# Pipelining of the transpose, mixing and product stages in `relation_tables`, with a two-slot `turned` buffer

A Trainium2 kernel in raw Bass, reviewed for correctness before it was run.

## The reference

~~~python
import numpy as np
import jax
import jax.numpy as jnp
def _softmax(x, axis=-1):
    return jax.nn.softmax(x, axis=axis)
def _gelu(x):
    return jax.nn.gelu(x, approximate=True)
def _silu(x):
    return jax.nn.silu(x)
def _sigmoid(x):
    return jax.nn.sigmoid(x)
def _layernorm(x, axis=-1, eps=1e-05):
    m = jnp.mean(x, axis=axis, keepdims=True)
    v = jnp.var(x, axis=axis, keepdims=True)
    return (x - m) / jnp.sqrt(v + eps)
def _scatter_add(tgt, idx, src, axis=0):
    return tgt.at[idx].add(src)
def _segment_sum(src, seg, n):
    return jax.ops.segment_sum(src, seg, n)
kernel_name = 'mk_gnn_resnorm_d4_gnn_r16_e3bad9'
def setup_inputs(seed: int=0):
    np.random.seed(seed)
    _w = jnp.asarray
    def _rec_inputs():
        import jax
        import jax.numpy as jnp
        _gk = jax.random.key(seed)
        x = -0.0002117 + 1 * jax.random.normal(jax.random.fold_in(_gk, 1), (3125, 256), jnp.float32)
        src = jax.random.randint(jax.random.fold_in(_gk, 2), (100000,), 0, 3125, jnp.int32)
        dst = jax.random.randint(jax.random.fold_in(_gk, 3), (100000,), 0, 3125, jnp.int32)
        _o = jnp.argsort(dst, stable=True)
        src = src[_o]
        dst = dst[_o]
        edge_type_8 = jax.random.randint(jax.random.fold_in(_gk, 13), (100000,), 0, 8, jnp.int32)
        edge_weight = jax.random.uniform(jax.random.fold_in(_gk, 14), (100000,), jnp.float32, 0.0, 0.999998)
        edge_weight_n2 = jax.random.uniform(jax.random.fold_in(_gk, 15), (100000,), jnp.float32, 0.0, 0.999998)
        return (x, src, dst, edge_type_8, edge_weight, edge_weight_n2)
    x, src, dst, edge_type_8, edge_weight, edge_weight_n2 = _rec_inputs()
    def _L0_gnn_setup():
        import jax, jax.numpy as jnp
        import numpy as np
        N_NODES = 6250
        N_EDGES = 50000
        DIM = 256
        EPS = 1e-05
        key = jax.random.key(seed)
        ks = jax.random.split(key, 12)
        H = DIM
        s = 1.0 / np.sqrt(H)
        s2 = 1.0 / np.sqrt(2 * H)
        return {'feat': jax.random.normal(ks[0], (N_NODES, DIM), dtype=jnp.float32), 'src': jax.random.randint(ks[1], (N_EDGES,), 0, N_NODES, dtype=jnp.int32), 'dst': jax.random.randint(ks[2], (N_EDGES,), 0, N_NODES, dtype=jnp.int32), 'iw': jax.random.uniform(ks[3], (N_EDGES,), dtype=jnp.float32), 'ow': jax.random.uniform(ks[4], (N_EDGES,), dtype=jnp.float32), 'gamma': jnp.ones((DIM,), jnp.float32), 'beta': jnp.zeros((DIM,), jnp.float32), 'W_in': jax.random.uniform(ks[5], (H, H), jnp.float32, -s, s), 'b_in': jax.random.uniform(ks[6], (H,), jnp.float32, -s, s), 'W_out': jax.random.uniform(ks[7], (H, H), jnp.float32, -s, s), 'b_out': jax.random.uniform(ks[8], (H,), jnp.float32, -s, s), 'W_x2i': jax.random.uniform(ks[9], (2 * H, 2 * H), jnp.float32, -s2, s2), 'b_x2i': jax.random.uniform(ks[10], (2 * H,), jnp.float32, -s2, s2), 'W_h2h': jax.random.uniform(ks[11], (H, 2 * H), jnp.float32, -s, s)}
    _L0_gnn_all = _L0_gnn_setup()
    _L0_gnn_in = {k: v for k, v in _L0_gnn_all.items() if k in ('gamma', 'beta', 'W_in', 'b_in', 'W_out', 'b_out', 'W_x2i', 'b_x2i', 'W_h2h')}
    del _L0_gnn_all
    def _L1_gnn_setup():
        import jax, jax.numpy as jnp
        import numpy as np
        N_NODES = 1250
        N_EDGES = 20000
        IN_DIM = 256
        OUT_DIM = 256
        NUM_RELS = 8
        NUM_BASES = 4
        key = jax.random.key(seed)
        k = jax.random.split(key, 7)
        return {'h': jax.random.normal(k[0], (N_NODES, IN_DIM), dtype=jnp.float32), 'basis': jax.random.normal(k[1], (NUM_BASES, IN_DIM, OUT_DIM), dtype=jnp.float32) * (6.0 / (IN_DIM + OUT_DIM)) ** 0.5, 'w_comp': jax.random.normal(k[2], (NUM_RELS, NUM_BASES), dtype=jnp.float32), 'bias': jax.random.normal(k[3], (OUT_DIM,), dtype=jnp.float32) * 0.01, 'src': jax.random.randint(k[4], (N_EDGES,), 0, N_NODES, dtype=jnp.int32), 'dst': jax.random.randint(k[5], (N_EDGES,), 0, N_NODES, dtype=jnp.int32), 'etype': jax.random.randint(k[6], (N_EDGES,), 0, NUM_RELS, dtype=jnp.int32)}
    _L1_gnn_all = _L1_gnn_setup()
    _L1_gnn_in = {k: v for k, v in _L1_gnn_all.items() if k in ('basis', 'w_comp', 'bias')}
    del _L1_gnn_all
    def _L2_gnn_setup():
        import jax, jax.numpy as jnp
        import numpy as np
        C = 1.0
        SQC = 1.0
        MIN_NORM = 1e-15
        PROJ_EPS = 0.004
        def _norm(x):
            return jnp.clip(jnp.linalg.norm(x, axis=-1, keepdims=True), MIN_NORM)
        def logmap0(x):
            n = _norm(x)
            return jnp.arctanh(jnp.minimum(SQC * n, 1.0 - 1e-07)) * x / (SQC * n)
        def expmap0(u):
            n = _norm(u)
            return jnp.tanh(SQC * n) * u / (SQC * n)
        def proj(x):
            n = _norm(x)
            maxn = (1.0 - PROJ_EPS) / SQC
            return jnp.where(n > maxn, x / n * maxn, x)
        def mobius_add(x, y):
            x2 = jnp.sum(x * x, -1, keepdims=True)
            y2 = jnp.sum(y * y, -1, keepdims=True)
            xy = jnp.sum(x * y, -1, keepdims=True)
            num = (1.0 + 2.0 * C * xy + C * y2) * x + (1.0 - C * x2) * y
            den = 1.0 + 2.0 * C * xy + C * C * x2 * y2
            return num / jnp.clip(den, MIN_NORM)
        N, E, DIN, H, DH = (3125, 50000, 256, 4, 64)
        key = jax.random.key(seed)
        k1, k2, k3, k4, k5, k6, k7 = jax.random.split(key, 7)
        x = proj(0.01 * jax.random.normal(k1, (N, DIN), jnp.float32))
        src = jax.random.randint(k2, (E,), 0, N)
        off = jax.random.randint(k3, (E,), 1, N)
        dst = (src + off) % N
        edge_index = jnp.stack([src, dst]).astype(jnp.int64)
        glorot = float(np.sqrt(2.0 / (DIN + H * DH)))
        W = glorot * jax.random.normal(k4, (H * DH, DIN), jnp.float32)
        b_lin = 0.01 * jax.random.normal(k5, (H * DH,), jnp.float32)
        ga = float(np.sqrt(6.0 / (1 + 2 * DH)))
        att = jax.random.uniform(k6, (H, 2 * DH), jnp.float32, -ga, ga)
        b_conv = jnp.zeros((H * DH,), jnp.float32)
        return {'x': x, 'edge_index': edge_index, 'W': W, 'b_lin': b_lin, 'att': att, 'b_conv': b_conv}
    _L2_gnn_all = _L2_gnn_setup()
    _L2_gnn_in = {k: v for k, v in _L2_gnn_all.items() if k in ('W', 'b_lin', 'att', 'b_conv')}
    del _L2_gnn_all
    def _L3_gnn_setup():
        import jax, jax.numpy as jnp
        import numpy as np
        N_NODES = 3125
        N_EDGES = 50000
        D_IN = 256
        D_OUT = 256
        N_REL = 8
        key = jax.random.key(seed)
        k_x, k_ei, k_et, k_w = jax.random.split(key, 4)
        x = jax.random.normal(k_x, (N_NODES, D_IN), dtype=jnp.float32)
        edge_index = jax.random.randint(k_ei, (2, N_EDGES), 0, N_NODES, dtype=jnp.int32)
        edge_type = jax.random.randint(k_et, (N_EDGES,), 0, N_REL, dtype=jnp.int32)
        limit = float(np.sqrt(6.0 / (D_IN + D_OUT)))
        weight = jax.random.uniform(k_w, (N_REL, D_IN, D_OUT), dtype=jnp.float32, minval=-limit, maxval=limit)
        bias = jnp.zeros((D_OUT,), dtype=jnp.float32)
        return {'x': x, 'edge_index': edge_index, 'edge_type': edge_type, 'weight': weight, 'bias': bias}
    _L3_gnn_all = _L3_gnn_setup()
    _L3_gnn_in = {k: v for k, v in _L3_gnn_all.items() if k in ('weight', 'bias')}
    del _L3_gnn_all
    return {'x': x, 'src': src, 'dst': dst, 'edge_type_8': edge_type_8, 'edge_weight': edge_weight, 'edge_weight_n2': edge_weight_n2, 'L0_gnn_gamma': _L0_gnn_in['gamma'], 'L0_gnn_beta': _L0_gnn_in['beta'], 'L0_gnn_W_in': _L0_gnn_in['W_in'], 'L0_gnn_b_in': _L0_gnn_in['b_in'], 'L0_gnn_W_out': _L0_gnn_in['W_out'], 'L0_gnn_b_out': _L0_gnn_in['b_out'], 'L0_gnn_W_x2i': _L0_gnn_in['W_x2i'], 'L0_gnn_b_x2i': _L0_gnn_in['b_x2i'], 'L0_gnn_W_h2h': _L0_gnn_in['W_h2h'], 'L1_gnn_basis': _L1_gnn_in['basis'], 'L1_gnn_w_comp': _L1_gnn_in['w_comp'], 'L1_gnn_bias': _L1_gnn_in['bias'], 'L2_gnn_W': _L2_gnn_in['W'], 'L2_gnn_b_lin': _L2_gnn_in['b_lin'], 'L2_gnn_att': _L2_gnn_in['att'], 'L2_gnn_b_conv': _L2_gnn_in['b_conv'], 'L3_gnn_weight': _L3_gnn_in['weight'], 'L3_gnn_bias': _L3_gnn_in['bias']}
def reference(x, src, dst, edge_type_8, edge_weight, edge_weight_n2, L0_gnn_gamma, L0_gnn_beta, L0_gnn_W_in, L0_gnn_b_in, L0_gnn_W_out, L0_gnn_b_out, L0_gnn_W_x2i, L0_gnn_b_x2i, L0_gnn_W_h2h, L1_gnn_basis, L1_gnn_w_comp, L1_gnn_bias, L2_gnn_W, L2_gnn_b_lin, L2_gnn_att, L2_gnn_b_conv, L3_gnn_weight, L3_gnn_bias):
    import jax
    import jax.numpy as jnp
    def _L0_gnn_ref(feat, src, dst, iw, ow, gamma, beta, W_in, b_in, W_out, b_out, W_x2i, b_x2i, W_h2h):
        import jax, jax.numpy as jnp
        import numpy as np
        N_NODES = 6250
        N_EDGES = 50000
        DIM = 256
        EPS = 1e-05
        N = feat.shape[0]
        num_steps = 1
        mean = jnp.mean(feat, axis=0)
        var = jnp.var(feat, axis=0)
        h = (feat - mean) * jax.lax.rsqrt(var + EPS) * gamma + beta
        for _ in range(num_steps):
            feat_in = h @ W_in + b_in
            feat_out = h @ W_out + b_out
            a_in = jax.ops.segment_sum(feat_in[src] * iw[:, None], dst, num_segments=N)
            a_out = jax.ops.segment_sum(feat_out[dst] * ow[:, None], src, num_segments=N)
            a = jnp.concatenate((a_in, a_out), axis=1)
            xi = a @ W_x2i + b_x2i
            hh = h @ W_h2h
            i_i, i_n = jnp.split(xi, 2, axis=1)
            h_i, h_n = jnp.split(hh, 2, axis=1)
            input_gate = jax.nn.sigmoid(i_i + h_i)
            new_gate = jnp.tanh(i_n + h_n)
            h = new_gate + input_gate * (h - new_gate)
        return h
    def _L1_gnn_ref(h, basis, w_comp, bias, src, dst, etype):
        import jax, jax.numpy as jnp
        import numpy as np
        N_NODES = 1250
        N_EDGES = 20000
        IN_DIM = 256
        OUT_DIM = 256
        NUM_RELS = 8
        NUM_BASES = 4
        in_dim, out_dim = (h.shape[1], basis.shape[2])
        num_rels = w_comp.shape[0]
        wr = basis.reshape(in_dim, NUM_BASES, out_dim)
        weight = jnp.einsum('rb,ibo->iro', w_comp, wr)
        weight = weight.reshape(num_rels, in_dim, out_dim)
        t = jnp.einsum('nd,rdo->rno', h, weight)
        msg = t[etype, src]
        agg = jax.ops.segment_sum(msg, dst, num_segments=h.shape[0])
        return jax.nn.relu(agg + bias)
    def _L2_gnn_ref(x, edge_index, W, b_lin, att, b_conv):
        import jax, jax.numpy as jnp
        import numpy as np
        C = 1.0
        SQC = 1.0
        MIN_NORM = 1e-15
        PROJ_EPS = 0.004
        def _norm(x):
            return jnp.clip(jnp.linalg.norm(x, axis=-1, keepdims=True), MIN_NORM)
        def logmap0(x):
            n = _norm(x)
            return jnp.arctanh(jnp.minimum(SQC * n, 1.0 - 1e-07)) * x / (SQC * n)
        def expmap0(u):
            n = _norm(u)
            return jnp.tanh(SQC * n) * u / (SQC * n)
        def proj(x):
            n = _norm(x)
            maxn = (1.0 - PROJ_EPS) / SQC
            return jnp.where(n > maxn, x / n * maxn, x)
        def mobius_add(x, y):
            x2 = jnp.sum(x * x, -1, keepdims=True)
            y2 = jnp.sum(y * y, -1, keepdims=True)
            xy = jnp.sum(x * y, -1, keepdims=True)
            num = (1.0 + 2.0 * C * xy + C * y2) * x + (1.0 - C * x2) * y
            den = 1.0 + 2.0 * C * xy + C * C * x2 * y2
            return num / jnp.clip(den, MIN_NORM)
        N, E, DIN, H, DH = (3125, 50000, 256, 4, 64)
        n = x.shape[0]
        xh = proj(expmap0(logmap0(x) @ W.T))
        hb = proj(expmap0(b_lin[None, :]))
        xh = proj(mobius_add(xh, hb))
        loop = jnp.arange(n)
        src = jnp.concatenate([edge_index[0], loop])
        dst = jnp.concatenate([edge_index[1], loop])
        logx = logmap0(xh).reshape(H, n, DH)
        s_i = jnp.einsum('hnd,hd->nh', logx, att[:, :DH])
        s_j = jnp.einsum('hnd,hd->nh', logx, att[:, DH:])
        alpha = jax.nn.leaky_relu(s_i[dst] + s_j[src], 0.2)
        m = jax.ops.segment_max(alpha, dst, num_segments=n)
        a = jnp.exp(alpha - m[dst])
        ssum = jax.ops.segment_sum(a, dst, num_segments=n)
        a = a / jnp.clip(ssum[dst], MIN_NORM)
        xj = jnp.take(logx, src, axis=1).transpose(1, 0, 2)
        out = jax.ops.segment_sum(xj * a[:, :, None], dst, num_segments=n)
        out = out.transpose(1, 0, 2).reshape(n, H * DH) + b_conv
        out = jax.nn.relu(out)
        return proj(expmap0(out))
    def _L3_gnn_ref(x, edge_index, edge_type, weight, bias):
        import jax, jax.numpy as jnp
        import numpy as np
        N_NODES = 3125
        N_EDGES = 50000
        D_IN = 256
        D_OUT = 256
        N_REL = 8
        num_nodes = x.shape[0]
        row, col = (edge_index[0], edge_index[1])
        xt = jnp.einsum('ni,rio->rno', x, weight)
        messages = xt[edge_type, col]
        out = jax.ops.segment_sum(messages, row, num_segments=num_nodes)
        return jax.nn.relu(out + bias)
    edge_index = jnp.stack([src, dst])
    x = _layernorm(x + _L0_gnn_ref(x, src, dst, edge_weight, edge_weight_n2, L0_gnn_gamma, L0_gnn_beta, L0_gnn_W_in, L0_gnn_b_in, L0_gnn_W_out, L0_gnn_b_out, L0_gnn_W_x2i, L0_gnn_b_x2i, L0_gnn_W_h2h), axis=-1)
    x = _layernorm(x + _L1_gnn_ref(x, L1_gnn_basis, L1_gnn_w_comp, L1_gnn_bias, src, dst, edge_type_8), axis=-1)
    x = _layernorm(x + _L2_gnn_ref(x, edge_index, L2_gnn_W, L2_gnn_b_lin, L2_gnn_att, L2_gnn_b_conv), axis=-1)
    x = _layernorm(x + _L3_gnn_ref(x, edge_index, edge_type_8, L3_gnn_weight, L3_gnn_bias), axis=-1)
    return x
_drawn_inputs = setup_inputs
def setup_inputs(seed=0):
    import zlib
    import numpy as np
    out = dict(_drawn_inputs(seed))
    spreads = {'L0_gnn_gamma': (1.0, 0.2),
     'L0_gnn_beta': (0.0, 0.1),
     'L2_gnn_b_conv': (0.0, 0.1),
     'L3_gnn_bias': (0.0, 0.435)}
    factors = {'L1_gnn_bias': 55.709, 'L2_gnn_b_lin': 64.0, 'L2_gnn_att': 8.0}
    for name, (base, spread) in spreads.items():
        noise = np.random.default_rng([zlib.crc32(name.encode()), seed]).standard_normal(out[name].shape)
        drawn = base * np.exp(spread * noise) if base else spread * noise
        out[name] = jnp.asarray(drawn.astype(out[name].dtype))
    for name, factor in factors.items():
        out[name] = (out[name] * factor).astype(out[name].dtype)
    return out
~~~

## The kernel before

This version passed the check below.

Parts that the change does not touch are left out, as marked.

~~~python
from contextlib import ExitStack
import numpy as np
import concourse.bass as bass
from concourse import mybir
F32 = mybir.dt.float32
BF16 = mybir.dt.bfloat16
I32 = mybir.dt.int32
I16 = mybir.dt.int16
ALU = mybir.AluOpType
ACT = mybir.ActivationFunctionType
AX = mybir.AxisListType
P = 128
N = 3125
E = 100000
D = 256
R = 8
NB = 4
H = 4
DH = D // H
T = -(-N // P)
NP = T * P
LAST = N - (T - 1) * P
BUCKETS = T + 1
GRP = 4
RING = 4
BODY = GRP * RING
EC = -(-E // (P * BODY)) * BODY
EH = EC // 2
PAIRS = -(-E // (2 * P)) + T
CH = -(-2 * PAIRS // BODY) * BODY
CHP = -(-(P * EC + BUCKETS * (2 * P - 1)) // (2 * P)) * 2 + GRP
LOOPS = CH // BODY
EPS = 1e-5
MAXN = 1.0 - 0.004
LARGEST = float(np.float32(1.0 - 1e-7))
STEP = 2.0 ** 100
# ... lines 37 to 55 left out
class Mem:
# ... lines 57 to 63 left out
    def sb(self, name, shape, dt=F32):
        return self.ctx.enter_context(self.nc.sbuf_tensor(f"{self.tag}_{name}", shape, dt))
    def ps(self, name, shape, dt=F32):
        return self.ctx.enter_context(self.nc.psum_tensor(f"{self.tag}_{name}", shape, dt))
    def sem(self, name):
        self.sems.append(self.nc.alloc_semaphore(f"{self.tag}_{name}"))
# ... lines 70 to 97 left out
def sort_edges(nc, g, a, h_dram):
    src, dst, etype, w_in, w_out = (a[n] for n in ("src", "dst", "edge_type_8", "edge_weight", "edge_weight_n2"))
    rec_dram = [nc.dram_tensor(f"records_by_{k}", (P * CHP, 4), F32) for k in ("dst", "src")]
    with ExitStack() as ctx:
# ... lines 102 to 170 left out
        def _(dve):
# ... lines 172 to 183 left out
            for k in range(2):
# ... lines 185 to 196 left out
                c.wait()
                with dve.Fori(0, BUCKETS) as b:
                    c.enter(b, 8)
                    nc.vector.tensor_scalar(hot[:], tile_no[:], g.iota[:, bass.ds(b, 1)], None,
                                            ALU.is_equal).then_inc(hot_ready, 1)
                    dve.wait_ge(ranked, b + (1 + BUCKETS * k))
                    for h in range(2):
                        c.step(nc.vector.tensor_tensor_scan(
                            running[:, h * EH:(h + 1) * EH], total[:, h, 0:EH], zeros[:],
                            base[:] if h == 0 else running[:, EH - 1:EH], ALU.add, ALU.max))
                        c.wait()
                    c.step(nc.vector.tensor_tensor(rank[:].rearrange("p (h c) -> p h c", h=2),
# ... lines 209 to 247 left out
            dve.sem_inc(h_ready, 1)
        @block.tensor
        def _(pe):
            for k in range(2):
                with pe.Fori(0, BUCKETS) as b:
                    pe.wait_ge(hot_ready, b + (1 + BUCKETS * k))
                    for h in range(2):
                        nc.tensor.matmul(before[:, h, 0:EH], g.minus_upto[:], hot[:, h * EH:(h + 1) * EH],
                                         start=True, stop=True)
                    for h in range(2):
                        last = nc.tensor.matmul(total[:, h, 0:EH], g.ones_b[:], hot[:, h * EH:(h + 1) * EH],
                                                start=True, stop=True)
                    last.then_inc(ranked, 1)
            pe.wait_ge(x_in, 64)
            for t in range(T):
                last = nc.tensor.matmul(p_mean[:, 0, 0:D], g.ones_f[:], g.x[:, t, :], start=t == 0, stop=t == T - 1)
            last.then_inc(summed, 1)
            pe.wait_ge(masked, 2)
            pe.wait_ge(squared, 1)
            for t in range(T):
                last = nc.tensor.matmul(p_mean[:, 1, 0:D], ones_last[:] if t == T - 1 else g.ones_f[:],
                                        g.tmp[:, t, :], start=t == 0, stop=t == T - 1)
            last.then_inc(summed, 1)
        @block.scalar
        def _(act):
            def stage(k, at, r):
                s = slice(r * GRP, (r + 1) * GRP)
                nc.scalar.copy(ring_place[:, s], place[k][:, bass.ds(at, GRP)])
                nc.scalar.copy(ring_rec[:, s, :], records[k][:, bass.ds(at, GRP), :]).then_inc(staged, 1)
            for k in range(2):
                act.wait_ge(placed, k + 1)
                if k:
                    roots.root(act, rstd[:], var[:])
                for r in range(RING):
                    if k:
                        act.wait_ge(landed[r], 16 * GRP * steps)
                    stage(k, r * GRP, r)
                with act.Fori(1, steps) as i:
                    for r in range(RING):
                        act.wait_ge(landed[r], i * (16 * GRP) + 16 * GRP * steps * k)
                        stage(k, i * BODY + r * GRP, r)
        @block.gpsimd
        def _(pool):
# ... lines 291 to 295 left out
            for k in range(2):
                with pool.Fori(0, steps) as i:
                    for r in range(RING):
                        pool.wait_ge(staged, i * RING + (r + 1 + RING * steps * k))
# ... lines 300 to 303 left out
def aggregate(nc, g, tag, k, table, words, word, acc, weighted, ones_column):
    width = words + ones_column
    with ExitStack() as ctx:
# ... lines 307 to 321 left out
        def _(act):
            def stage(at, r):
                nc.scalar.copy(ring_row[:, r * GRP:(r + 1) * GRP],
                               g.rec[k][:, bass.ds(at, GRP), word]).then_inc(staged, 1)
            for r in range(RING):
                stage(r * GRP, r)
            with act.Fori(1, LOOPS) as i:
                for r in range(RING):
                    act.wait_ge(summed, i * RING + (r + 1 - RING))
                    stage(i * BODY + r * GRP, r)
        @block.gpsimd
        def _(pool):
            if ones_column:
                nc.gpsimd.memset(rows[:, :, words:width], 1.0).then_inc(ready, 1)
            with pool.Fori(0, LOOPS) as i:
                for r in range(RING):
                    pool.wait_ge(staged, i * RING + (r + 1))
                    pool.sem_inc(tick, 1)
                    for j in range(r * GRP, (r + 1) * GRP):
                        pool.indirect_dma_start(rows[:, j, 0:words], None, table, bass.IndirectOffsetOnAxis(
                            ap=ring_row[:, j:j + 1], axis=0)).then_inc(landed[r], 16)
        @block.tensor
        def _(pe):
            if ones_column:
                pe.wait_ge(ready, 1)
            with pe.Fori(0, LOOPS) as i:
                for r in range(RING):
                    pe.wait_ge(landed[r], i * (16 * GRP) + 16 * GRP)
                    pe.wait_ge(hot_ready, i * RING + (r + 1))
                    pe.wait_ge(psum_free, i * RING + (r + 1))
                    for q in range(GRP):
                        j = r * GRP + q
                        last = nc.tensor.matmul(sums[:, 2 * r + q // 2, 0:width], hot[:, j, :], rows[:, j, :],
                                                start=q % 2 == 0, stop=q % 2 == 1)
                    last.then_inc(summed, 1)
        @block.vector
        def _(dve):
            def build(at, r):
                for q in range(GRP):
                    last = nc.vector.tensor_scalar(
                        hot[:, r * GRP + q, :], g.iota[:, 0:P], g.rec[k][:, bass.ds(at + q, 1), 2],
                        g.rec[k][:, bass.ds(at + q, 1), 3] if weighted else None,
                        ALU.is_equal, ALU.mult if weighted else ALU.bypass)
                last.then_inc(hot_ready, 1)
            dve.sem_inc(psum_free, RING)
            build(0, 0)
            with dve.Fori(0, LOOPS) as i:
                tiles = tiles_of(nc, mybir.EngineType.DVE, g.pair_tile[k], i * (BODY // 2), BODY // 2)
                for r in range(RING):
# ... lines 371 to 420 left out
def in_pairs(eng, count, body):
    with eng.Fori(0, count // 2) as u:
        body(u * 2, 0)
        body(u * 2 + 1, 1)
    if count % 2:
        body(count - 1, (count - 1) % 2)
def in_turns(eng, body):
    body(0)
    with eng.Fori(1, LOOPS - 1) as i:
        body(i)
    body(LOOPS - 1)
# ... lines 432 to 441 left out
def normalise(nc, g, ln, dve, c, v):
    stats, mean, var, tmp = ln.stats, ln.mean, ln.var, ln.tmp
    with dve.Fori(0, T) as t:
        c.enter(t, 1)
        c.step(nc.vector.bn_stats(stats[:, bass.ds(t, 1), :].rearrange("p t s -> p (t s)"),
# ... lines 447 to 460 left out
def gated_update(nc, g, a):
    with ExitStack() as ctx:
# ... lines 463 to 472 left out
        side = m.sb("side", [P, 2, 3])
        turned = m.sb("turned", [P, 2, 6, P])
        side_t = m.sb("side_t", [3, 2, P])
        gate = m.sb("gate", [P, 2, 2, D])
        tmp = m.sb("tmp", [P, D])
        roots, ln = Roots(nc, m), NormTiles(m)
        p_w = m.ps("p_w", [P, 512])
        p_t = m.ps("p_t", [P, 2, 8, P])
        p_g = m.ps("p_g", [P, 2, 512])
        cleared, loaded, product, copied, staged, turn, back, gates, acted, vec, done = (m.sem(n) for n in (
            "cleared", "loaded", "product", "copied", "staged", "turn", "back", "gates", "acted", "vec", "done"))
        block = ctx.enter_context(nc.Block())
        @block.sync
        def _(sp):
# ... lines 487 to 495 left out
            sp.dma_start(b_x[:], a["L0_gnn_b_x2i"].rearrange("(a d) -> a d", a=1)).then_inc(loaded, 16)
        @block.tensor
        def _(pe):
            pe.wait_ge(loaded, 144)
            for n in range(2):
                for i in range(2):
                    if n + i:
                        pe.wait_ge(copied, 2 * n + i)
                    for s in range(2):
                        last = nc.tensor.matmul(p_w[:], w_first[:, n, s, i * P:(i + 1) * P], w_x[:, 2 * n + s, :],
                                                start=s == 0, stop=s == 1)
                    last.then_inc(product, 1)
            for s in range(4):
                nc.tensor.matmul(p_g[0:3, 0, :], b_cols[:, s, :], w_x[:, s, :], start=s == 0, stop=False)
            nc.tensor.matmul(p_g[0:3, 0, :], unit[:], b_x[:], start=False, stop=True).then_inc(product, 1)
            pe.wait_ge(copied, 5)
            def transposes(t, b):
                pe.wait_ge(staged, t * 4 + 4)
                for s in range(6):
                    nc.tensor.transpose(p_t[:, b, s, :], tile[:, b, s // 2, (s % 2) * P:(s % 2 + 1) * P], g.ident[:])
                nc.tensor.transpose(p_t[0:3, b, 6, :], side[:, b, :], g.ident[:]).then_inc(turn, 1)
            def products(t, b):
                pe.wait_ge(back, t * 3 + 3)
                pe.wait_ge(acted, t + 1)
                for s in range(6):
                    nc.tensor.matmul(p_g[:, b, :], turned[:, b, s, :], w_all[:, s, :], start=s == 0, stop=False)
                nc.tensor.matmul(p_g[:, b, :], side_t[:, b, :], b_all[:], start=False, stop=True).then_inc(gates, 1)
            def step(t, b):
                transposes(t + 1, 1 - b)
# ... lines 525 to 529 left out
        def _(act):
            act.sem_inc(acted, 2)
            def stage(t, b):
                nc.scalar.copy(tile[:, b, 0, :], g.acc[:, bass.ds(t, 1), 0:D].rearrange("p t d -> p (t d)")).then_inc(staged, 1)
                nc.scalar.copy(tile[:, b, 1, :], g.acc2[:, bass.ds(t, 1), 0:D].rearrange("p t d -> p (t d)")).then_inc(staged, 1)
            def back_of(t, b):
                act.wait_ge(turn, t + 1)
                nc.scalar.copy(turned[:, b, 0:4, :], p_t[:, b, 0:4, :]).then_inc(back, 1)
            def tanhs(t, b):
                act.wait_ge(gates, t + 1)
# ... lines 540 to 555 left out
        def _(dve):
# ... lines 557 to 563 left out
            v.did(nc.vector.tensor_copy(sides[:, :, 1], g.acc2[:, 0:T, D]))
            dve.sem_inc(done, 2)
            for s in range(4):
                dve.wait_ge(product, s + 1)
                nc.vector.tensor_copy(w_all[:, s, :], p_w[:]).then_inc(copied, 1)
            dve.wait_ge(product, 5)
            nc.vector.tensor_copy(b_all[:], p_g[0:3, 0, :]).then_inc(copied, 1)
            def stage(t, b):
                nc.vector.tensor_copy(side[:, b, :], sides[:, bass.ds(t, 1), :].rearrange("p t d -> p (t d)")).then_inc(staged, 1)
                nc.vector.tensor_copy(tile[:, b, 2, :], g.h[:, bass.ds(t, 1), :].rearrange("p t d -> p (t d)")).then_inc(staged, 1)
            def back_of(t, b):
                dve.wait_ge(turn, t + 1)
                nc.vector.tensor_copy(side_t[:, b, :], p_t[0:3, b, 6, :]).then_inc(back, 1)
                nc.vector.tensor_copy(turned[:, b, 4:6, :], p_t[:, b, 4:6, :]).then_inc(back, 1)
            def update(t, b):
                c.enter(t, 5)
                x = g.x[:, bass.ds(t, 1), :].rearrange("p t d -> p (t d)")
                dve.wait_ge(acted, t + 3)
                v.tt(tmp[:], g.h[:, bass.ds(t, 1), :].rearrange("p t d -> p (t d)"), gate[:, b, 1, :], ALU.subtract)
                v.ts(gate[:, b, 0, :], gate[:, b, 0, :], 0.5, ALU.mult, 0.5, ALU.add)
                v.tt(tmp[:], tmp[:], gate[:, b, 0, :], ALU.mult)
                v.tt(tmp[:], tmp[:], gate[:, b, 1, :], ALU.add)
                v.tt(x, x, tmp[:], ALU.add)
                dve.sem_inc(done, 1)
            def step(t, b):
                back_of(t + 1, 1 - b)
                stage(t + 2, b)
                update(t, b)
            stage(0, 0)
            back_of(0, 0)
            stage(1, 1)
            in_pairs(dve, T - 2, step)
            back_of(T - 1, (T - 1) % 2)
            update(T - 2, (T - 2) % 2)
            update(T - 1, (T - 1) % 2)
            c.leave(T)
            normalise(nc, g, ln, dve, c, v)
def relation_tables(nc, g, a, tag, t_dram, relational):
    parts = 2 if relational else 1
    with ExitStack() as ctx:
        m = Mem(nc, ctx, tag)
        w = m.sb("w", [P, parts, R, D])
        mix = m.sb("mix", [P, 2, P])
        comp = m.sb("comp", [P, NB])
        tile = m.sb("tile", [P, D])
        turned = m.sb("turned", [P, 2, P])
        mixed = m.sb("mixed", [P, P])
        table = m.sb("table", [P, 2, R, D])
        p_t = m.ps("p_t", [P, 2, P])
        p_m = m.ps("p_m", [P, P])
        p_o = m.ps("p_o", [P, 4, 2, D])
        loaded, made, staged, turn, back, mixing, unmixed, product, low_out, high_out = (m.sem(n) for n in (
            "loaded", "made", "staged", "turn", "back", "mixing", "unmixed", "product", "low_out", "high_out"))
        stored = [m.sem(f"stored_{q}") for q in range(2)]
        loads = 16 * (2 if relational else 1 + P // R)
        block = ctx.enter_context(nc.Block())
        @block.sync
        def _(sp):
            if relational:
                for s in range(2):
                    sp.dma_start(w[:, s, :, :], a["L3_gnn_weight"][:, s * P:(s + 1) * P, :]
                                 .rearrange("r p o -> p r o")).then_inc(loaded, 16)
            else:
                sp.dma_start(w[:, 0, :, :], a["L1_gnn_basis"].rearrange("b i o -> (b i) o")
                             .rearrange("(r p) o -> p r o", p=P)).then_inc(loaded, 16)
                for n in range(P // R):
                    sp.dma_start(comp[n * R:(n + 1) * R, :], a["L1_gnn_w_comp"]).then_inc(loaded, 16)
            def store(t, q):
                sp.wait_ge(low_out, t + 2)
                sp.wait_ge(high_out, t + 2)
                sp.dma_start(t_dram.ap()[bass.ds(t * (P * R), P * R), :].rearrange("(p r) d -> p (r d)", r=R),
                             table[:, q, :, :].rearrange("p r d -> p (r d)")).then_inc(stored[q], 16)
            with sp.Fori(0, T // 2) as t:
                for q in range(2):
                    store(t * 2 + q, q)
            store(T - 1, 0)
            sp.wait_ge(stored[0], 16 * (T // 2 + 1))
            sp.wait_ge(stored[1], 16 * (T // 2))
        @block.gpsimd
        def _(pool):
            if not relational:
                pool.wait_ge(loaded, loads)
                for s in range(2):
                    nc.gpsimd.tensor_copy(mix[:, s, :].rearrange("p (j b) -> p j b", b=NB),
                                          comp[:].unsqueeze(1).broadcast_to([P, P // NB, NB])).then_inc(made, 1)
                pool.wait_ge(made, 2)
                for s in range(2):
                    v = mix[:, s, :].rearrange("p (j b) -> p j b", b=NB)
                    nc.gpsimd.affine_select(out=v, in_=v, compare_op=ALU.is_ge, fill=0.0, base=P * s,
                                            pattern=[[-R, P // NB], [0, NB]], channel_multiplier=1).then_inc(made, 1)
                pool.wait_ge(made, 4)
                for s in range(2):
                    v = mix[:, s, :].rearrange("p (j b) -> p j b", b=NB)
                    nc.gpsimd.affine_select(out=v, in_=v, compare_op=ALU.is_ge, fill=0.0, base=R - 1 - P * s,
                                            pattern=[[R, P // NB], [0, NB]], channel_multiplier=-1).then_inc(made, 1)
        @block.tensor
        def _(pe):
            pe.wait_ge(loaded, loads)
            if not relational:
                pe.wait_ge(made, 6)
            with pe.Fori(0, T) as t:
                pe.wait_ge(staged, t + 1)
                for s in range(2):
                    last = nc.tensor.transpose(p_t[:, s, :], tile[:, s * P:(s + 1) * P], g.ident[:])
                last.then_inc(turn, 1)
                pe.wait_ge(back, t + 1)
                if not relational:
                    for s in range(2):
                        last = nc.tensor.matmul(p_m[:], mix[:, s, :], turned[:, s, :], start=s == 0, stop=s == 1)
                    last.then_inc(mixing, 1)
                    pe.wait_ge(unmixed, t + 1)
                pe.wait_ge(low_out, t + 1)
                pe.wait_ge(high_out, t + 1)
                for q in range(4):
                    for s in range(parts):
                        last = nc.tensor.matmul(p_o[:, q, :, :], turned[:, s, :] if relational else mixed[:],
                                                w[:, s, 2 * q:2 * q + 2, :], start=s == 0, stop=s == parts - 1)
                    if q % 2:
                        last.then_inc(product, 1)
        @block.scalar
        def _(act):
            act.sem_inc(low_out, 1)
            def tile_work(t, q, refill):
                act.wait_ge(turn, t + 1)
                nc.scalar.copy(turned[:], p_t[:]).then_inc(back, 1)
                act.wait_ge(product, t * 2 + 1)
                if refill is not None:
                    act.wait_ge(stored[q], refill)
                nc.scalar.copy(table[:, q, 0:4, :], p_o[:, 0:2, :, :].rearrange("p a b d -> p (a b) d")
                               ).then_inc(low_out, 1)
            for q in range(2):
                tile_work(q, q, None)
            with act.Fori(1, T // 2) as i:
                for q in range(2):
                    tile_work(i * 2 + q, q, i * 16)
            tile_work(T - 1, 0, 16 * (T // 2))
        @block.vector
        def _(dve):
            dve.sem_inc(high_out, 1)
            nc.vector.memset(g.acc[:], 0.0)
            nc.vector.tensor_copy(tile[:], g.x[:, 0, :]).then_inc(staged, 1)
            def tile_work(t, q, refill, more):
                if not relational:
                    dve.wait_ge(mixing, t + 1)
                    nc.vector.tensor_copy(mixed[:], p_m[:]).then_inc(unmixed, 1)
                if more:
                    dve.wait_ge(turn, t + 1)
                    nc.vector.tensor_copy(tile[:], g.x[:, bass.ds(t + 1, 1), :].rearrange("p t d -> p (t d)")
                                          ).then_inc(staged, 1)
                dve.wait_ge(product, t * 2 + 2)
                if refill is not None:
                    dve.wait_ge(stored[q], refill)
                nc.vector.tensor_copy(table[:, q, 4:8, :], p_o[:, 2:4, :, :].rearrange("p a b d -> p (a b) d")
                                      ).then_inc(high_out, 1)
            for q in range(2):
                tile_work(q, q, None, True)
            with dve.Fori(1, T // 2) as i:
                for q in range(2):
                    tile_work(i * 2 + q, q, i * 16, True)
            tile_work(T - 1, 0, 16 * (T // 2), False)
def relu_update(nc, g, tag, bias_ap, after=None, out=None):
    with ExitStack() as ctx:
        m = Mem(nc, ctx, tag)
        bias = m.sb("bias", [P, D])
        loaded, vec, ready, stored = m.sem("loaded"), m.sem("vec"), m.sem("ready"), m.sem("stored")
        roots, ln = Roots(nc, m), NormTiles(m)
        block = ctx.enter_context(nc.Block())
        @block.scalar
        def _(act):
            roots.root(act, ln.root[:], ln.var[:])
        @block.sync
        def _(sp):
            sp.dma_start(bias[:], row_of_all(bias_ap)).then_inc(loaded, 16)
            if out is not None:
                sp.wait_ge(ready, 1)
                sp.dma_start(out[0:(T - 1) * P, :].rearrange("(t p) d -> p t d", p=P), g.x[:, 0:T - 1, :]
                             ).then_inc(stored, 16)
                sp.dma_start(out[(T - 1) * P:N, :], g.x[0:LAST, T - 1, :]).then_inc(stored, 16)
                sp.wait_ge(stored, 32)
        @block.vector
        def _(dve):
# ... lines 745 to 753 left out
def hyperbolic_prepare(nc, g, a, lx_dram, msg_dram, sj_dram):
    with ExitStack() as ctx:
# ... lines 756 to 759 left out
        tile = m.sb("tile", [P, D])
        turned = m.sb("turned", [P, 2, P])
        p_t = m.ps("p_t", [P, 4, P])
        p_w = m.ps("p_w", [P, 512])
        loaded, staged, turn, back, product, copied, vec, logs, lx_out, lx_in, scored, tables, thrown, tanhs, lns = (
            m.sem(n) for n in ("loaded", "staged", "turn", "back", "product", "copied", "vec", "logs", "lx_out",
                               "lx_in", "scored", "tables", "thrown", "tanhs", "lns"))
        logs_of = {n: m.sem(f"log_of_{n}") for n in "xur"}
# ... lines 768 to 775 left out
        def _(sp):
# ... lines 777 to 793 left out
            sp.wait_ge(tables, 48)
        @block.tensor
        def _(pe):
            pe.wait_ge(loaded, 48)
            with pe.Fori(0, T) as t:
                pe.wait_ge(staged, t + 1)
                for q in range(2):
                    last = nc.tensor.transpose(p_t[:, q, :], tile[:, q * P:(q + 1) * P], g.ident[:])
                last.then_inc(turn, 1)
                pe.wait_ge(back, t + 1)
                pe.wait_ge(copied, t + 1)
                for q in range(2):
                    last = nc.tensor.matmul(p_w[:, 0:D], turned[:, q, :], w[:, q, :], start=q == 0, stop=q == 1)
                last.then_inc(product, 1)
        @block.scalar
        def _(act):
            act.sem_inc(copied, 1)
            with act.Fori(0, T) as t:
                act.wait_ge(turn, t + 1)
                nc.scalar.copy(turned[:], p_t[:, 0:2, :]).then_inc(back, 1)
                act.wait_ge(product, t + 1)
                nc.scalar.copy(y[:, bass.ds(t, 1), :].rearrange("p t d -> p (t d)"), p_w[:, 0:D]).then_inc(copied, 1)
            roots.root(act, b["nb"][:], b["bb"][:])
            roots.root(act, s["nx"][:], s["xx"][:])
# ... lines 818 to 828 left out
        def _(dve):
            c = Count(dve, vec)
            v = Vector(nc, dve, c, roots)
            nc.vector.tensor_copy(tile[:], g.x[:, 0, :]).then_inc(staged, 1)
            with dve.Fori(1, T) as t:
                dve.wait_ge(turn, t)
                nc.vector.tensor_copy(tile[:], g.x[:, bass.ds(t, 1), :].rearrange("p t d -> p (t d)")
# ... lines 836 to 861 left out
            S = {n: t[:] for n, t in s.items()}
# ... lines 863 to 931 left out
def neighbour_max(nc, g, sj_dram):
    PER = GRP * H
    with ExitStack() as ctx:
# ... lines 935 to 942 left out
        rest = m.sb("rest", [P, (T + 1) * 2 * H])
        p_t = m.ps("p_t", [P, 2, H, P])
        staged, tick, taken, vec, copied, turn, reduced, placed, away_ready = (m.sem(n) for n in (
            "staged", "tick", "taken", "vec", "copied", "turn", "reduced", "placed", "away_ready"))
# ... lines 947 to 950 left out
        def _(act):
            def stage(at, r):
                nc.scalar.copy(ring_row[:, r * GRP:(r + 1) * GRP],
                               g.rec[0][:, bass.ds(at, GRP), 0]).then_inc(staged, 1)
            act.wait_ge(placed, 1)
# ... lines 956 to 960 left out
            for r in range(RING):
                stage(r * GRP, r)
                distance(r * GRP, r)
            with act.Fori(1, LOOPS) as i:
                for r in range(RING):
                    act.wait_ge(taken, i * (RING * PER) + (r + 1 - RING) * PER)
# ... lines 967 to 969 left out
            act.sem_inc(turn, 1)
            with act.Fori(0, T) as t:
                act.wait_ge(turn, t + 1)
                nc.scalar.copy(four[:].rearrange("p h n -> p (h n)"),
                               low[:, bass.ds(t, 1), :, :].rearrange("p t h n -> p (t h n)")).then_inc(copied, 1)
        @block.gpsimd
        def _(pool):
            with pool.Fori(0, LOOPS) as i:
                for r in range(RING):
                    pool.wait_ge(staged, i * RING + (r + 1))
                    pool.sem_inc(tick, 1)
                    for j in range(r * GRP, (r + 1) * GRP):
                        pool.indirect_dma_start(rows[:, j, :], None, sj_dram.ap(), bass.IndirectOffsetOnAxis(
                            ap=ring_row[:, j:j + 1], axis=0)).then_inc(landed[r], 16)
        @block.tensor
        def _(pe):
            with pe.Fori(0, T) as t:
                pe.wait_ge(copied, t + 1)
                pe.wait_ge(reduced, t + 1)
                for h in range(H):
                    last = nc.tensor.transpose(p_t[:, 0, h, :], four[:, h, :], g.ident[:])
                last.then_inc(turn, 1)
        @block.vector
        def _(dve):
# ... lines 994 to 998 left out
            def turn_of(i):
                t.enter(i, RING * PER)
                tiles = tiles_of(nc, mybir.EngineType.DVE, g.pair_tile[0], i * (BODY // 2), BODY // 2)
                for r in range(RING):
                    dve.wait_ge(away_ready, i * RING + (r + 1))
                    dve.wait_ge(landed[r], i * (16 * GRP) + 16 * GRP)
                    for q in range(GRP):
                        for h in range(H):
                            if not (isinstance(i, int) and i + r + q == 0):
                                t.wait(H - 1)
                            at = low[:, bass.ds(tiles[2 * r + q // 2], 1), h, :].rearrange("p t n -> p (t n)")
# ... lines 1010 to 1012 left out
            turn_of(0)
            with dve.Fori(1, LOOPS) as i:
                turn_of(i)
            t.leave(LOOPS)
            t.wait()
            dve.sem_inc(reduced, 1)
            with dve.Fori(0, T) as t:
                dve.wait_ge(turn, t + 2)
                nc.vector.tensor_reduce(best[:, bass.ds(t, 1), :].rearrange("p t h -> p (t h)"), p_t[:, 0, :, :],
                                        AX.X, ALU.min).then_inc(reduced, 1)
            dve.wait_ge(reduced, T + 1)
# ... lines 1024 to 1037 left out
def attend(nc, g, msg_dram):
    W = D + H
    PARTS = 3 * 2 * H
    with ExitStack() as ctx:
# ... lines 1042 to 1051 left out
        sums = m.ps("sums", [P, 4, 512])
        p_t = m.ps("p_t", [P, 2, 2 * GRP, P], BF16)
        p_s = m.ps("p_s", [P, 2, 512])
        (staged, tick, hot_ready, widened, turn, back, looked, alphas, exps, ready, summed, added, vec, psum_free) = (
            m.sem(n) for n in ("staged", "tick", "hot_ready", "widened", "turn", "back", "looked", "alphas", "exps", "ready",
                               "summed", "added", "vec", "psum_free"))
        landed = [m.sem(f"landed_{r}") for r in range(RING)]
        block = ctx.enter_context(nc.Block())
        @block.gpsimd
        def _(pool):
            with pool.Fori(0, LOOPS) as i:
                for r in range(RING):
                    pool.wait_ge(staged, i * RING + (r + 1))
# ... lines 1065 to 1069 left out
        def _(act):
            def stage(at, r):
                nc.scalar.copy(ring_row[:, r * GRP:(r + 1) * GRP],
                               g.rec[0][:, bass.ds(at, GRP), 0]).then_inc(staged, 1)
            for r in range(RING):
                stage(r * GRP, r)
            def back_of(i, r):
                act.wait_ge(turn, i * RING + (r + 1))
                nc.scalar.copy(hot_t[:, r % 2, :, :], p_t[:, r % 2, 0:GRP, :]).then_inc(back, 1)
            def widen(i, r):
                act.wait_ge(hot_ready, i * RING + (r + 1))
                s = slice((r % RING) * GRP, (r % RING + 1) * GRP)
                nc.scalar.copy(hot[:, s, :], hot_b[:, s, :]).then_inc(widened, 1)
            def turn_of(i, first=False, last=False):
                for r in range(RING):
                    if not (last and r == RING - 1):
                        back_of(i, r + 1)
                        widen(i, r + 1)
                    act.wait_ge(alphas, i * RING + (r + 1))
                    nc.scalar.activation(weighted[:, r * GRP:(r + 1) * GRP, D:W], alpha[:, r % 2, :, :],
                                         ACT.Exp).then_inc(exps, 1)
                    if not (first and r == 0 or last and r > 0):
                        act.wait_ge(ready, i * RING + r)
                        stage(i * BODY + ((r - 1) * GRP + BODY), (r - 1) % RING)
            back_of(0, 0)
            widen(0, 0)
            turn_of(0, first=True)
            with act.Fori(1, LOOPS - 1) as i:
                turn_of(i)
            turn_of(LOOPS - 1, last=True)
        @block.tensor
        def _(pe):
            def turn_over(i, r):
                pe.wait_ge(hot_ready, i * RING + (r + 1))
                for q in range(GRP):
                    last = nc.tensor.transpose(p_t[:, r % 2, q, :], hot_b[:, (r % RING) * GRP + q, :], g.ident_b[:])
                last.then_inc(turn, 1)
            def look(i, r, tiles):
                pe.wait_ge(back, i * RING + (r + 1))
                for q in range(GRP):
                    last = nc.tensor.matmul(p_s[:, r % 2, PARTS * q:PARTS * (q + 1)], hot_t[:, r % 2, q, :],
                                            g.sm3[:, bass.ds(tiles[q // 2], 1), :].rearrange("p t s -> p (t s)"),
                                            start=True, stop=True)
                last.then_inc(looked, 1)
            def turn_of(i, last_turn=False):
                tiles = tiles_of(nc, mybir.EngineType.PE, g.pair_tile[0], i * (BODY // 2) + 2, BODY // 2)
                for r in range(RING):
                    n = i * RING + (r + 1)
                    if not (last_turn and r >= RING - 2):
                        turn_over(i, r + 2)
                    if not (last_turn and r == RING - 1):
                        look(i, r + 1, tiles[2 * r:2 * r + 2])
                    pe.wait_ge(widened, n)
                    pe.wait_ge(ready, n)
                    pe.wait_ge(psum_free, n)
                    for q in range(GRP):
                        last = nc.tensor.matmul(sums[:, 2 * (r % 2) + q // 2, 0:W], hot[:, r * GRP + q, :],
                                                weighted[:, r * GRP + q, :], start=q % 2 == 0, stop=q % 2 == 1)
                    last.then_inc(summed, 1)
            turn_over(0, 0)
            look(0, 0, tiles_of(nc, mybir.EngineType.PE, g.pair_tile[0], 0, 2))
            turn_over(0, 1)
            with pe.Fori(0, LOOPS - 1) as i:
                turn_of(i)
            turn_of(LOOPS - 1, True)
        @block.vector
        def _(dve):
# ... lines 1137 to 1147 left out
            def add(i, r, tiles):
                dve.wait_ge(summed, i * RING + (r + 1))
                for q in range(2):
                    if not (isinstance(i, int) and i + r + q == 0):
                        dve.wait_ge(added, i * (2 * RING) + (2 * r + q))
                    at = g.acc[:, bass.ds(tiles[q], 1), 0:W].rearrange("p t d -> p (t d)")
# ... lines 1154 to 1156 left out
            def scores(i, r, one_hot=None):
# ... lines 1158 to 1161 left out
                def then(ins, q=None):
                    c.step(ins)
                    if one_hot and q is not None:
                        one_hot(q)
                    c.wait()
# ... lines 1167 to 1173 left out
                dve.sem_inc(alphas, 1)
            def turn_of(i, first=False, last_turn=False):
                if not last_turn:
                    c.enter(i, RING * 5)
                if first:
                    tiles = (None, None, *tiles_of(nc, mybir.EngineType.DVE, g.pair_tile[0], 0, BODY // 2 - 2))
                else:
                    tiles = tiles_of(nc, mybir.EngineType.DVE, g.pair_tile[0], i * (BODY // 2) - 2, BODY // 2)
                for r in range(RING):
# ... lines 1183 to 1207 left out
def hyperbolic_finish(nc, g, a, msg_dram, o_dram):
    W = D + H
# ... lines 1210 to 1281 left out
def build(nc, a, out):
    dram = lambda name, shape: nc.dram_tensor(name, shape, F32)
# ... lines 1284 to 1334 left out
_TURNED = {"L0_gnn_W_in": "L0_gnn_W_in_T", "L0_gnn_W_out": "L0_gnn_W_out_T", "L2_gnn_W": "L2_gnn_W_T"}
def kernel(**inputs):
# ... lines 1337 to 1342 left out
    for name, a in inputs.items():
# ... lines 1344 to 1347 left out
        args[name] = nc.dram_tensor(f"in_{name}", a.shape, _mybir.dt.from_np(a.dtype), kind="ExternalInput").ap()
    out = nc.dram_tensor("out_0", (N, D), F32, kind="ExternalOutput").ap()
# ... lines 1350 to 1352 left out
~~~

## The change

The change overlaps neighbouring node tiles while the per-relation tables are built. The tensor engine transposes tile t+1 before it issues the products of tile t. The scalar engine brings that transpose back into the other half of a two-slot `turned`. The wait for a free `p_o` is also split, so that the wait for the scalar engine's copy stands right before the low half and the wait for the vector engine's right before the high half.

~~~diff
--- before.py
+++ after.py
@@ -605,9 +605,9 @@
         w = m.sb("w", [P, parts, R, D])
         mix = m.sb("mix", [P, 2, P])
         comp = m.sb("comp", [P, NB])
         tile = m.sb("tile", [P, D])
-        turned = m.sb("turned", [P, 2, P])
+        turned = m.sb("turned", [P, 2, 2, P])
         mixed = m.sb("mixed", [P, P])
         table = m.sb("table", [P, 2, R, D])
         p_t = m.ps("p_t", [P, 2, P])
         p_m = m.ps("p_m", [P, P])
@@ -660,44 +660,57 @@
         def _(pe):
             pe.wait_ge(loaded, loads)
             if not relational:
                 pe.wait_ge(made, 6)
-            with pe.Fori(0, T) as t:
+            def turn_over(t):
                 pe.wait_ge(staged, t + 1)
                 for s in range(2):
                     last = nc.tensor.transpose(p_t[:, s, :], tile[:, s * P:(s + 1) * P], g.ident[:])
                 last.then_inc(turn, 1)
+            def tile_work(t, z, more):
                 pe.wait_ge(back, t + 1)
                 if not relational:
                     for s in range(2):
-                        last = nc.tensor.matmul(p_m[:], mix[:, s, :], turned[:, s, :], start=s == 0, stop=s == 1)
+                        last = nc.tensor.matmul(p_m[:], mix[:, s, :], turned[:, z, s, :], start=s == 0, stop=s == 1)
                     last.then_inc(mixing, 1)
+                if more:
+                    turn_over(t + 1)
+                if not relational:
                     pe.wait_ge(unmixed, t + 1)
-                pe.wait_ge(low_out, t + 1)
-                pe.wait_ge(high_out, t + 1)
                 for q in range(4):
+                    if q % 2 == 0:
+                        pe.wait_ge(high_out if q else low_out, t + 1)
                     for s in range(parts):
-                        last = nc.tensor.matmul(p_o[:, q, :, :], turned[:, s, :] if relational else mixed[:],
+                        last = nc.tensor.matmul(p_o[:, q, :, :], turned[:, z, s, :] if relational else mixed[:],
                                                 w[:, s, 2 * q:2 * q + 2, :], start=s == 0, stop=s == parts - 1)
                     if q % 2:
                         last.then_inc(product, 1)
+            turn_over(0)
+            with pe.Fori(0, T // 2) as i:
+                for z in range(2):
+                    tile_work(i * 2 + z, z, True)
+            tile_work(T - 1, 0, False)
         @block.scalar
         def _(act):
             act.sem_inc(low_out, 1)
-            def tile_work(t, q, refill):
+            def turned_back(t, q):
                 act.wait_ge(turn, t + 1)
-                nc.scalar.copy(turned[:], p_t[:]).then_inc(back, 1)
+                nc.scalar.copy(turned[:, q, :, :], p_t[:]).then_inc(back, 1)
+            def tile_work(t, q, refill, more=True):
+                if more:
+                    turned_back(t + 1, 1 - q)
                 act.wait_ge(product, t * 2 + 1)
                 if refill is not None:
                     act.wait_ge(stored[q], refill)
                 nc.scalar.copy(table[:, q, 0:4, :], p_o[:, 0:2, :, :].rearrange("p a b d -> p (a b) d")
                                ).then_inc(low_out, 1)
+            turned_back(0, 0)
             for q in range(2):
                 tile_work(q, q, None)
             with act.Fori(1, T // 2) as i:
                 for q in range(2):
                     tile_work(i * 2 + q, q, i * 16)
-            tile_work(T - 1, 0, 16 * (T // 2))
+            tile_work(T - 1, 0, 16 * (T // 2), more=False)
         @block.vector
         def _(dve):
             dve.sem_inc(high_out, 1)
             nc.vector.memset(g.acc[:], 0.0)
~~~

## The check

The check is the build for the chip, then a run in the instruction-level simulator with its race detector on. The run must end, and the outputs must be finite and agree with the reference within bounds. The ways it can end:

A. it passes
B. a data race: two accesses to the same memory (SBUF, PSUM or DRAM) that nothing orders, a PSUM bank conflict among them
C. a semaphore race: a wait that different increments can meet, or an increment or clear that is not ordered with a wait and can change what the wait sees
D. deadlock or hang: instructions wait on each other for ever, whether the build finds the cycle, the simulator stops, or the run times out
E. NaN or inf turns up in an output or on the way
F. wrong values: finite, but they differ from the reference by more than the check allows
G. a read of memory that was never written or still holds another tile's data, or an access out of bounds
H. the build refuses the kernel: no space, an operand or instruction that the hardware rules do not allow, or a check of the builder such as low-precision accumulation
I. the chip stops the program with an error

## The review, before the run

T = 25, so `T // 2` = 12. PE runs tiles 0 to 23 in the loop and tile 24 after it with z = 0, which is 24 % 2.

**`turned`, the riskiest buffer.** ACT writes slot 1-q for tile t+1 in `turned_back(t + 1, 1 - q)`, after `act.wait_ge(turn, t + 1)` with the argument t+1, so turn >= t+2. The last readers of that slot are PE's matmuls of tile t-1. PE issues these before `turn_over(t + 1)`, which sits inside `tile_work(t, ...)`. Matmuls complete in program order (the Trainium skill, "TensorE: Matmul & The Clock Gate"), so turn = t+2 proves that those reads are over. Both sides use the tile's parity, and PE reads only after `pe.wait_ge(back, t + 1)`.

**`p_t`, still one slot.** PE overwrites it for tile t+1 after back >= t+1, which is ACT's copy of tile t. ACT reads tile t+1 after turn >= t+2. PE cannot write tile t+2 before back >= t+2. Safe.

**`p_t` and `p_m`, which deserve the least trust.** They take 1 KiB and 512 bytes, and the argument here supposes that they share a bank. The transposes of t+1 now fall between the mixing product and the wait on `unmixed`, so PE could be writing while DVE reads `p_m`.
- DVE increments `staged` to t+2 only on the `tile` copy that follows `tensor_copy(mixed[:], p_m[:])` in its in-order queue.
- `turn_over(t + 1)` waits for staged >= t+2, so the `p_m` read is over before the transposes start.
- ACT's read of `p_t` for t+1 ends before back = t+2, and PE writes `p_m` for t+1 only after that.
- The `p_m` accumulation pair is issued back to back, so no transpose can clear its written bits midway.

A shared bank is therefore harmless.

**`mixed` and `p_m` reuse.** DVE rewrites `mixed` for t+1 after mixing >= t+2, which is behind all products of tile t on PE. PE rewrites `p_m` for t+1 after it has waited for unmixed >= t+1. Safe.

**`tile`.** DVE overwrites it with t+1 after turn >= t+1, when the transposes of t have finished. Safe.

**`p_o`.** `high_out if q else low_out` gives low_out at q = 0 and high_out at q = 2. ACT reads `p_o[:, 0:2]` and DVE reads `p_o[:, 2:4]`, so each wait guards the half about to be written. Each q is 512 fp32, one bank, and its output must fit a bank. PE writing banks 0 and 1 of t+1 while DVE reads banks 2 and 3 of t is therefore no bank conflict. The initial `sem_inc(..., 1)` makes t+1 mean t earlier copies.

**Counts.**
- `staged`: 1 + 24 = 25, and PE waits up to 25.
- `turn`: 1 + 24 = 25, and ACT waits up to 25.
- `back`: 1 + 24 = 25, because the last ACT call has `more=False`; PE waits up to 25.
- `mixing` and `unmixed`: 25 each when not relational.
- `product`: 50, and DVE's last wait is 50.
- Each of these semaphores is raised by one engine only, in order.

**Deadlock.** ACT waits for turn t+2 before it drains tile t. PE reaches that transpose before the products of t, needing only back t+1, already posted, and staged t+2. DVE posts staged t+2 after mixing t+1, turn t+1 and its work on t-1, and PE issued all of these earlier. The `stored` refills depend on copies two tiles back, which ACT and DVE have already issued. No cycle. The relational path drops the mixing steps and keeps the same order.

**Table stores.** The SP waits on `low_out` and `high_out` and the `stored[q]` refills are unchanged.

**Shapes and space.** `turned[:, q, :, :]` is [P, 2, P], matching `p_t[:]`. `turned[:, z, s, :]` is [P, P]. The extra cost is 1 KiB per partition. The relational phase needs about 37 KiB of its own, and the visible tiles of `gated_update` suggest that phase needs more, so space should hold.

**Numerics and initialisation.** The operands and accumulation order are the same as before. Every `turned` slot is written before its first read.

Chances: A 93%, B 2.5%, C 0.5%, D 1.5%, E 0.3%, F 0.7%, G 0.5%, H 0.8%, I 0.2%.

Forecast: A

## The result

The version passed the check.

## Which parts matter

Each of these was run through the same check:

- the change without its part at lines 609 to 609 (from `turned = m.sb("turned", [P, 2, P])`) of the kernel before: was refused by the build ("IndexError: too many indices for AP: access pattern is 3-dimensional, but 4 were indexed /   line 1330, in build: relation_tables(nc, g, a, "mix", t_dram[0], False) /   line 659, in relation_tables: @block.tensor")
- the change without its part at lines 669 to 679 (from `pe.wait_ge(back, t + 1)`) of the kernel before: was refused by the build ("AssertionError: matmul output free dimension mismatch: expected 256 (rhs free dimension), but got 128 /   line 1326, in build: relation_tables(nc, g, a, "mix", t_dram[0], False) /   line 659, in relation_tables: @block.tensor")

## Why

**`turned` has two slots, and the tile's parity picks the slot on both engines.** ACT writes tile t+1 into slot 1-q through `turned_back(t + 1, 1 - q)`, after turn >= t+2. PE raises that count with the transposes in `turn_over(t + 1)`. Those come after the matmuls of tile t-1, the last readers of that slot, and matmuls finish in program order.

The second slot is needed in the relational phase. There the products read `turned[:, z, s, :]` directly and stand after `turn_over(t + 1)`, so with one slot ACT's copy of t+1 could overwrite what they read (not run). In the mixing phase only the `p_m` matmuls read `turned`. They stand before `turn_over`, so one slot would have been ordered there.

**The new order on PE does not deadlock.** For tile t, PE runs the mixing matmuls, then the transposes of t+1, then `pe.wait_ge(unmixed, t + 1)` and the products. DVE waits for `mixing`, copies `p_m`, waits for turn >= t+1, and only then fills `tile` and raises `staged` to t+2. All that PE owes DVE up to there stands earlier in PE's code.

With `turn_over(t + 1)` placed before the mixing matmuls, PE would wait for staged t+2. DVE, at its earlier wait `dve.wait_ge(mixing, t + 1)`, would wait for matmuls that PE had not yet reached. That is a cycle (not run).

**`p_t` keeps one slot.** PE writes tile t+1 only after back >= t+1, which is ACT's copy of tile t out of it.

**`p_m` is safe even if it shares a bank with `p_t`.** DVE's read of `p_m` comes before the `tile` copy that raises `staged`, and the transposes wait for `staged`. ACT's read of `p_t` for t+1 ends before back = t+2, which PE awaits before it writes `p_m` again. The two `p_m` matmuls of a tile stand together, so no transpose falls inside the accumulation.

**The split wait on `p_o` matches the readers.** `pe.wait_ge(high_out if q else low_out, t + 1)` runs at q = 0 and q = 2. ACT reads `p_o[:, 0:2]` and DVE reads `p_o[:, 2:4]`, and each q fills one bank of 512 fp32. Exchanging the two names would guard each half by the other engine's copy, leaving PE's write of the low half racing ACT's read (not run).

**The counts close.** T = 25. PE covers tiles 0 to 23 in the loop and tile 24 after it with z = 0. `staged`, `turn` and `back` each reach 25. ACT's last call has `more=False`, so it does not wait for a 26th transpose.

**What the runs settle.** The whole change passed. Both runs with a part left out were refused by the build over shape. With the old `turned`, four indices met three dimensions. With the old lines 669 to 679 of PE's loop, from the wait on `back` to the product matmul, a missing slot index gave a free size of 256 where the output has 128. They show that allocation and indexing must change together. They test none of the orderings above, which rest on the code and on the pass with the race detector on.

The time gained is not settled.

## On a chip

The pass leaves open whether the closer overlap of PE with ACT and DVE on PSUM stays free of bank collisions on silicon. The Trainium skill's page "PSUM — Partial Sum Buffer" says that such a collision is a hardware error per bank and 32-partition quadrant. By the code's waits no two engines meet in one bank, but no chip run is shown.

## The review in hindsight

The forecast was right. The deciding steps were the `turned` paragraph, which ties ACT's write of slot 1-q to turn = t+2 and so to the end of tile t-1's matmuls, and the deadlock paragraph, which checks that PE owes DVE nothing later in its own code. The review also showed that bank sharing of `p_t` and `p_m` would be harmless, without needing to know the allocation.

One thing could have been sharper. It treats the two slots alike for both phases, though only the relational products read `turned` after the next transposes. That does not change the result.

## What to carry to other kernels

When a stage for tile t+1 is moved ahead of the work on tile t, list every buffer that the moved stage lets another engine overwrite, and find its last reader on the far side of the move. Then check that whatever the moved stage waits for is posted without anything that now stands later in the same engine's code. When a wait is split by halves, match each semaphore to the engine that reads that half, and check that the halves lie in different PSUM banks. A build refusal over shape when a part is left out says nothing about ordering.
